# A change to a kernel

A Trainium2 kernel in raw Bass. Each change is traced through the code before it is run; then its result is given, and at the end why.

## The inputs

The reference program's inputs, by name, type and shape:

~~~text
x: float32 [16, 112, 256]
ctx_1024: float32 [16, 375, 256]
mask_Bx1xSxS2_if1: int32 [16, 1, 112, 375]
L0_attn_Wq: float32 [256, 256]
L0_attn_bq: float32 [256]
L0_attn_Wk: float32 [256, 256]
L0_attn_bk: float32 [256]
L0_attn_Wv: float32 [256, 256]
L0_attn_bv: float32 [256]
L0_attn_Wo: float32 [256, 256]
L0_xattn_Wq: float32 [256, 256]
L0_xattn_bq: float32 [256]
L0_xattn_Wk: float32 [256, 256]
L0_xattn_bk: float32 [256]
L0_xattn_Wv: float32 [256, 256]
L0_xattn_bv: float32 [256]
L0_xattn_Wo: float32 [256, 256]
L0_xattn_bo: float32 [256]
L0_ffn_gate_w: float32 [1024, 256]
L0_ffn_up_w: float32 [1024, 256]
L0_ffn_down_w: float32 [256, 1024]
L0_ffn_s_in: float32 [1]
L0_ffn_s_in_down: float32 [1]
~~~

## The kernel

This version passes the check below. Parts that the changes do not touch are left out, as marked.

~~~python
from contextlib import ExitStack
import concourse.bass as bass
from concourse import mybir
FP32, BF16, I32 = mybir.dt.float32, mybir.dt.bfloat16, mybir.dt.int32
RMAX = bass.bass_isa.ReduceOp.max
ALU, ACT, AX = mybir.AluOpType, mybir.ActivationFunctionType, mybir.AxisListType
B, TOK, D = 16, 112, 256
H, DH = 16, 16
KEYS = 375
NKC, KP = 3, 125
FF = 1024
P = 128
NE = D // P
# ... lines 14 to 16 left out
NT = B * TOK // P
# ... lines 18 to 20 left out
HALF = TOK // 2
# ... lines 22 to 26 left out
class Count:
    def __init__(self):
        self.n = 0
    def value(self):
        return self.n
class Links(Count):
# ... lines 33 to 35 left out
    def __call__(self, ins):
        self.n += 1
        ins.then_inc(self.sem, 1)
        self.eng.wait_ge(self.sem, self.value())
def wait(eng, sem, value):
    if isinstance(value, int) and value <= 0:
        return
    eng.wait_ge(sem, value)
def decoder_layer(nc, x, ctx_in, mask, a_wq, a_bq, a_wk, a_bk, a_wv, a_bv, a_wo,
                  c_wq, c_bq, c_wk, c_bk, c_wv, c_bv, c_wo, c_bo,
                  w_gate, w_up, w_down, s_in, s_in_down, out):
    with ExitStack() as stack:
        attention = ExitStack()
        def sb(name, shape, dt=FP32):
            return attention.enter_context(nc.sbuf_tensor(name, shape, dt))
        def keep(name, shape, dt=FP32):
            return stack.enter_context(nc.sbuf_tensor(name, shape, dt))
        def sem(name):
            return stack.enter_context(nc.semaphore(name))
        xsx = keep("xsx", [TOK, B, D + 2])
        xs, mv = xsx[:, :, 0:D], xsx[:, :, D:D + 2]
        identb = keep("identb", [P, P], BF16)
# ... lines 58 to 67 left out
        cq, ck, cv, cwo = (sb(n, [P, NE, D]) for n in ("cq", "ck", "cv", "cwo"))
# ... lines 69 to 77 left out
        def load_mask(sp, b, r):
            halves = mask[b, 0].rearrange("(u t) k -> t u k", u=2)
            for n in range(2):
                sp.dma_start(mask_sb[64 * n:64 * n + HALF, r], halves).then_inc(in_mask[r], 16)
        one = ExitStack()
        def sa(name, shape, dt=FP32):
            return one.enter_context(nc.sbuf_tensor("a_" + name, shape, dt))
        def pa(name, shape, dt=FP32):
            return one.enter_context(nc.psum_tensor("a_" + name, shape, dt))
# ... lines 87 to 96 left out
        v, both = sa("v", [TOK, 4, NPAIR, 3, DH]), sa("both", [TOK, 3, DH])
# ... lines 98 to 119 left out
        LAG, WFIRST, WN = 2, 6, 6
# ... lines 121 to 129 left out
        with nc.Block() as block:
            @block.sync
            def _(sp):
# ... lines 133 to 147 left out
                for dst, bias, rows in ((cbv, c_bv, KP), (cbo, c_bo, TOK)):
                    sp.dma_start(dst[:], bias.unsqueeze(0).to_broadcast([rows, D])).then_inc(ld_c, 16)
# ... lines 150 to 158 left out
            def _(pool):
                pool.memset(identf[:], 0.0).then_inc(s["link_p"], 1)
                pool.memset(identb[:], 0.0).then_inc(s["link_p"], 1)
# ... lines 162 to 211 left out
                for t in range(B + LAG + 1):
# ... lines 213 to 218 left out
                    i, second = (t - WFIRST) // 2, (t - WFIRST) % 2
# ... lines 220 to 228 left out
            def _(dve):
# ... lines 230 to 273 left out
                def residual(b):
                    dve.wait_ge(s["y_ps"], b + 1)
                    dve.wait_ge(s["biased"], b + 1)
                    dve.tensor_tensor(xs[:, b, :], y_ps, xs[:, b, :], ALU.add).then_inc(s["y_read"], 1)
                    dve.wait_ge(s["y_read"], b + 1)
                    link(dve.bn_stats(stats[:, b % 2], xs[:, b, :]))
                    dve.bn_aggr(mv[:, b, :], stats[:, b % 2])
# ... lines 281 to 310 left out
                def weights(t):
# ... lines 312 to 319 left out
                    i, second = (t - WFIRST) // 2, (t - WFIRST) % 2
# ... lines 321 to 337 left out
            def _(act):
# ... lines 339 to 343 left out
                for n, g in enumerate((s_in, s_in_down)):
                    act.dma_start(gs[:, n:n + 1], g.unsqueeze(0).to_broadcast([P, 1])).then_inc(ld_g, 16)
# ... lines 346 to 350 left out
                def weight_copy(n, dst):
                    act.wait_ge(s["w_ps"], n + 1)
                    act.copy(dst[:].rearrange("p a b -> p (a b)"), s_ps[:, n]).then_inc(s["w_sb"], 1)
# ... lines 354 to 357 left out
                for t in range(B + LAG + 1):
                    b = t - LAG
                    if t < B:
                        act.wait_ge(s["xnT_ps"], t + 1)
                        wait(act, s["v_ps"], t - 1)
                        act.copy(xnT[:, t % 2].rearrange("p a t -> p (a t)"), xv_ps[:, 0:NE * TOK]).then_inc(s["xnT"], 1)
# ... lines 364 to 369 left out
                    if 0 <= b < B:
                        act.wait_ge(s["mT_ps"], b + 1)
                        wait(act, s["s2_ps"], b)
                        act.copy(mT[:], mT_ps).then_inc(s["mT"], 1)
                        act.wait_ge(s["s2_ps"], b + 1)
                        wait(act, s["pv"], b)
                        for u in range(2):
                            act.activation(ex[:, 2 * u:2 * u + 2].rearrange("p j g q -> p j (g q)"),
                                           s_ps[0:TOK, 2 * u:2 * u + 2, 0:4 * TOK], ACT.Exp).then_inc(s["exp"], 1)
                    if t < B:
# ... lines 380 to 389 left out
                        if t == 0:
                            act.wait_ge(s["bv_ps"], 1)
                            act.copy(bv_row[:], y_ps).then_inc(s["bv_row"], 1)
                        act.wait_ge(s["v_ps"], t + 1)
                        wait(act, s["pv"], t - 3)
                        act.copy(v[:, t % 4, :, 0:3:2, :], two_heads(v_ps)).then_inc(s["v"], 1)
                    if LAG <= t < B - 1:
                        normal(t + 1)
                    i, second = (t - WFIRST) // 2, (t - WFIRST) % 2
# ... lines 399 to 402 left out
            def _(pe):
                def weight_T(n):
                    pe.wait_ge(ld_w[n], 16)
                    for c in range(NE):
                        for a in range(NE):
                            o = (c * NE + a) * P
                            last = pe.transpose(s_ps[:, n, o:o + P], raw[:, n, a, c * P:(c + 1) * P], identf[:])
                    last.then_inc(s["w_ps"], 1)
# ... lines 411 to 413 left out
                def score_rows(b):
                    pe.wait_ge(s["qz"], b + 1)
                    wait(pe, s["exp"], 2 * b)
                    for j in range(4):
                        pe.matmul(s_ps[0:TOK, j, 0:4 * TOK], aux[32 * j:32 * j + 2],
                                  corner[32 * j:32 * j + 2].rearrange("p g k -> p (g k)"), start=True, stop=False,
                                  skip_group_check=True)
# ... lines 421 to 426 left out
                def score_columns(b):
                    pe.wait_ge(s["mT"], b + 1)
                    for j in range(4):
                        pe.matmul(s_ps[0:TOK, j, 0:4 * TOK], aux[32 * j:32 * j + 3],
                                  mT[32 * j:32 * j + 3].rearrange("p g q -> p (g q)"), start=True, stop=False,
                                  skip_group_check=True)
# ... lines 433 to 439 left out
                def head_outputs(b):
                    pe.wait_ge(s["exp"], 2 * b + 2)
                    pe.wait_ge(s["v"], b + 1)
                    wait(pe, s["oT"], b)
                    for c in range(NE):
                        for n in range(2):
                            for j in range(4):
                                pe.matmul(ho_ps[32 * j:32 * j + 32, c * TOK:(c + 1) * TOK],
                                          v[:, b % 4, 4 * c + j, n:n + 2].rearrange("p s d -> p (s d)"),
                                          ex[:, j, 2 * c + n], start=(c == 0 and n == 0), stop=(n == 1),
                                          skip_group_check=True)
# ... lines 451 to 486 left out
                def value(b):
                    for c in range(NE):
                        last = pe.matmul(v_ps, xnT[:, b % 2, c], wvT[:, c, :], start=(c == 0), stop=(c == NE - 1))
                    last.then_inc(s["v_ps"], 1)
                for t in range(B + LAG + 1):
# ... lines 492 to 502 left out
                    if t < B:
                        if t == 0:
                            pe.wait_ge(s["w_sb"], 2)
# ... lines 506 to 510 left out
                    if t < B:
                        projected(t, 1, wkT)
                        if t == 0:
                            weight_T(3)
                            pe.wait_ge(s["w_sb"], 3)
                        value(t)
                    if t == 0:
                        pe.wait_ge(s["w_sb"], 4)
# ... lines 519 to 523 left out
        def deviations(var_sem, pow_sem, shift_sem):
            with nc.Block() as block:
                @block.vector
                def _(dve):
# ... lines 528 to 532 left out
                def _(pool):
# ... lines 534 to 536 left out
        NPT = NT // 2
        HC = 2 * FF
        HBK, XBK = HC // BLK, 2 * D // BLK
# ... lines 540 to 551 left out
        ctxT = sb("ctxT", [P, 2, NE, KEYS])
        pen = sb("pen", [P, 2, 2, NKC, KP], BF16)
        ones, bv_parts = sb("ones", [P, KP], BF16), sb("bv_parts", [P, D], BF16)
# ... lines 555 to 557 left out
        x_varp, x_rstd, x_shift_t, x_half = (sb(n, [P, NT]) for n in ("x_varp", "x_rstd", "x_sh", "x_half"))
# ... lines 559 to 561 left out
        x_unit, x_t = sb("x_unit", [P, 2 * D]), sb("x_t", [P, 2 * D])
        x_mag, x_r = sb("x_mag", [P, 2 * D], BF16), sb("x_r", [P, 2 * D], BF16)
        x_amax, x_sc, x_su, x_dq, x_inv = (sb("x_" + n, [P, XBK]) for n in ("amax", "sc", "su", "dq", "inv"))
# ... lines 565 to 579 left out
        scores = attention.enter_context(nc.psum_tensor("scores", [P, 4, 512], FP32))
        head_out = attention.enter_context(nc.psum_tensor("head_out", [P, 512], FP32))
        small = attention.enter_context(nc.psum_tensor("small", [P, 512], FP32))
        wide = attention.enter_context(nc.psum_tensor("wide", [P, 2, 512], FP32))
        gate_ps, up_ps = scores[:, 0:2], scores[:, 2:4]
        xT_ps = wide[:, 0].bitcast(BF16)[:, 0:2 * D].rearrange("p (a c t) -> p a c t", a=2, c=NE)
        hT_ps = wide[:, 1].bitcast(BF16).rearrange("p (c t) -> p c t", c=FF // P)
# ... lines 587 to 593 stand in the diff
        def pair_output(h):
            c, j = h // 2 // 4, h // 2 % 4
            return head_out[32 * j:32 * j + 32, c * TOK:(c + 1) * TOK]
        def pair_values(rows, r, kc, h):
            return v[0:rows, r, kc, h // 2, h % 2:h % 2 + 2, :].rearrange("p s d -> p (s d)")
        def blocks(ap):
            return ap.rearrange("p (n s) -> p n s", s=BLK)
        def spread(ap, n):
            return ap.unsqueeze(2).to_broadcast([P, n, BLK])
# ... lines 603 to 612 left out
        def pair_begun(n):
            return next((p for p in range(NPT - 1) if last_batch(p) + 2 == n), None)
        def in_turn(b):
            return (b, b % 2, b // 2) if 0 <= b < B else None
        WT = 6
        def values_read(b):
            return 3 * b + 3
        s = {n: sem("c_" + n) for n in (
# ... lines 621 to 627 stand in the diff
        stored = [sem(f"stored{r}") for r in range(2)]
        with nc.Block() as block:
            @block.sync
            def _(sp):
                for n in range(B + 2):
                    if n + 1 >= 2 and n + 1 < B:
                        wait(sp, s["ctxT_ps"], n)
                        load_context(sp, n + 1, (n + 1) % 2)
                        wait(sp, s["pen"], n)
# ... lines 637 to 650 left out
            def _(dve):
# ... lines 652 to 655 left out
                def value_bias():
                    rest = cbv
                    for n in range(3):
                        link(dve.tensor_copy(bv_part[:], rest[:]))
                        last = dve.tensor_copy(bv_parts[32 * n:32 * n + 1, :], bv_part[32 * n:32 * n + 1, :])
                        if n < 2:
                            link(dve.tensor_tensor(bv_rest[:], rest[:], bv_part[:], ALU.subtract))
                            rest = bv_rest
                    last.then_inc(s["bv_parts"], 1)
                dve.memset(x_half[:], -0.5)
                dve.tensor_scalar(g6[:], gs[:], 1.0 / FP4_MAX, None, ALU.mult)
                link(dve.tensor_scalar(rg[:], gs[:], 1.0 + 2.0 ** -22, None, ALU.mult))
                link(dve.reciprocal(rg[:], rg[:]))
                dve.tensor_scalar(g6_x[:], g6[:, 0:1].to_broadcast([P, XBK]), 1.0, None, ALU.mult)
# ... lines 670 to 676 stand in the diff
                    dve.tensor_reduce(negmax[0:KP, :],
                                      scores[0:KP, :, 0:4 * TOK].rearrange("p j (h t) -> p t j h", h=4),
                                      AX.XY, ALU.max, negate=True).then_inc(s["max"], 1)
                def head_sum(q, kc, u):
                    b, r, _ = q
                    half = slice(u * HALF, (u + 1) * HALF)
                    wait(dve, s["exp"], 6 * b + 2 * kc + 2)
                    link(dve.tensor_reduce(den[0:KP, kc, half], ex2[0:KP, kc, :, half, :].rearrange("p g t s -> p t g s"),
                                           AX.XY, ALU.add))
                def inverse(q, kc):
                    b, r, _ = q
                    dve.reciprocal(rden[0:KP, kc, :], den[0:KP, kc, :]).then_inc(s["rden"], 1)
                def penalty(q):
                    b, r, half = q
                    wait(dve, in_mask[r], 32 * half + 32)
                    wait(dve, s["s_ps"], 3 * b - 3)
                    dve.tensor_scalar(pen[:, r], mask_sb[:, r].rearrange("t u (p c) -> t u c p", c=NKC), 0, PEN,
                                      ALU.is_equal, ALU.mult).then_inc(s["pen"], 1)
                def residual(q):
                    b, r, _ = q
                    wait(dve, s["y_ps"], b + 1)
                    wait(dve, s["biased"], b + 1)
                    dve.tensor_tensor(xs[:, b, :], small[0:TOK, 0:D], xs[:, b, :], ALU.add).then_inc(s["x2"], 1)
                def x_statistics(p):
                    dve.wait_ge(x_in[p], 16 * sum(tile // 2 == p for _, _, tile, _, _ in pieces()))
                    for t in (2 * p, 2 * p + 1):
                        last = dve.bn_stats(x_stat[:, t, :], xt[:, t, :])
                    link(last)
                def x_variance(p):
                    for t in (2 * p, 2 * p + 1):
                        last = dve.bn_aggr(x_mv[:, t, :], x_stat[:, t, :])
                    link(last)
                    dve.tensor_scalar(x_varp[:, 2 * p:2 * p + 2], x_mv[:, 2 * p:2 * p + 2, 1], EPS, None, ALU.add
                                      ).then_inc(s["x_var"], 1)
                def x_shift(p):
                    dve.wait_ge(s["x_rstd"], p + 1)
                    dve.scalar_tensor_tensor(out=x_shift_t[:, 2 * p:2 * p + 2], in0=x_mv[:, 2 * p:2 * p + 2, 0], scalar=-1.0,
                                             in1=x_rstd[:, 2 * p:2 * p + 2], op0=ALU.mult, op1=ALU.mult
                                             ).then_inc(s["x_shift"], 1)
                def x_block_max(p):
                    dve.wait_ge(s["x_norm"], 2 * p + 2)
                    dve.tensor_reduce(x_amax[:], blocks(x_unit[:]), AX.X, ALU.max,
                                      apply_absolute_value=True).then_inc(s["x_amax"], 1)
                def x_inverse(p):
                    dve.wait_ge(s["x_dq"], p + 1)
                    wait(dve, s["x_t"], p)
                    dve.reciprocal(x_inv[:], x_dq[:]).then_inc(s["x_inv"], 1)
                def x_shifted(p):
                    dve.wait_ge(s["x_mag"], p + 1)
                    dve.scalar_tensor_tensor(out=x_t[:], in0=x_mag[:], scalar=FP4_SHIFT, in1=x_t[:],
                                             op0=ALU.max, op1=ALU.add).then_inc(s["x_sum"], 1)
                def x_rounded(p):
                    dve.wait_ge(s["x_sum"], p + 1)
                    wait(dve, s["x_q"], p)
                    link(dve.scalar_tensor_tensor(out=x_r[:], in0=x_mag[:], scalar=FP4_SHIFT, in1=x_t[:],
                                                  op0=ALU.max, op1=ALU.subtract))
                    dve.tensor_scalar(x_r[:], x_r[:], FP4_MAX, -FP4_MAX, ALU.min, ALU.max).then_inc(s["x_r"], 1)
# ... lines 734 to 766 left out
                def output(p):
                    dve.wait_ge(s["d_ps"], p + 1)
                    wait(dve, stored[p % 2], 16 * (p // 2))
                    dve.scalar_tensor_tensor(out=ores[:, p % 2], in0=y_ps, scalar=alpha[:, 2:3],
                                             in1=xt[:, 2 * p:2 * p + 2, :], op0=ALU.mult, op1=ALU.add
# ... lines 772 to 825 stand in the diff
                for k in range(1, NPT + 1):
                    scales(k - 1)
                    if k < NPT:
                        hidden(k, 0)
                    if k >= 3:
                        output(k - 3)
                    if k == 1:
                        x_inverse(NPT - 2)
                        x_statistics(NPT - 1)
# ... lines 835 to 852 left out
            def _(act):
                def half_exp(q, kc, i):
                    b, r, _ = q
                    wait(act, s["sm_ps"], 6 * b + 2 * kc + i + 1)
                    wait(act, s["pv"], 3 * b + kc - 2)
                    act.activation(ex2[0:KP, kc, 4 * i:4 * i + 4].rearrange("p (j m) t s -> p j m s t", m=NE),
                                   scores[0:KP, 2 * i:2 * i + 2, 0:4 * TOK].rearrange("p j (m s t) -> p j m s t", m=NE, s=2),
                                   ACT.Exp).then_inc(s["exp"], 1)
# ... lines 861 to 864 left out
                def input_copy(q):
                    b, r, _ = q
                    wait(act, s["xnT_ps"], b + 1)
                    wait(act, s["q_ps"], b - 1)
                    act.copy(xnT[:, r].rearrange("p a t -> p (a t)"), small[:, 0:NE * TOK]).then_inc(s["small_read"], 1)
                def context_copy(q):
                    b, r, _ = q
                    wait(act, s["ctxT_ps"], b + 1)
                    wait(act, s["v_ps"], b - 1)
                    act.copy(ctxT[:, r], wide[:, :, 0:KEYS]).then_inc(s["wide_read"], 1)
                def values(q):
                    b, r, _ = q
                    wait(act, s["v_ps"], b + 1)
                    wait(act, s["pv"], 3 * b - 3)
                    act.copy(v[0:KP, r, :, :, 0:3:2, :].rearrange("p k n s d -> p (k n) s d"),
                             wide[0:KP].rearrange("p a b -> p (a b)")[:, 0:NKC * D].rearrange("p (n s d) -> p n s d", s=2, d=DH)
                             ).then_inc(s["wide_read"], 1)
                def queries(q):
                    b, r, _ = q
                    wait(act, s["q_ps"], b + 1)
                    wait(act, s["qz"], b - 1)
                    for m in range(NE):
# ... lines 887 to 895 stand in the diff
                    wait(act, s["y_ps"], b - 1)
                    act.copy(oT[:, r].rearrange("p g t -> p (g t)"), head_out[:, 0:NE * TOK]).then_inc(s["oT"], 1)
                def keys(q, m):
                    b, r, _ = q
                    wait(act, s["k_ps"], 2 * b + m + 1)
                    wait(act, s["s_ps"], 3 * b - 3)
                    last = act.activation(kT[:, r, m], wide[:, m, 0:KEYS], ACT.Identity, bias=cbk[:, m:m + 1])
                    if m == NE - 1:
                        last.then_inc(s["wide_read"], 1)
                def x_normal(p):
                    act.wait_ge(s["x_shift"], p + 1)
                    wait(act, s["x_t"], p)
                    for a in range(2):
                        t = 2 * p + a
                        act.activation(x_unit[:, a * D:(a + 1) * D], xt[:, t, :], ACT.Identity,
                                       bias=x_shift_t[:, t:t + 1], scale=x_rstd[:, t:t + 1]).then_inc(s["x_norm"], 1)
                def x_magnitude(p):
                    act.wait_ge(s["x_t"], p + 1)
                    wait(act, s["x_r"], p)
                    act.activation(x_mag[:], x_t[:], ACT.Abs, scale=FP4_SHIFT).then_inc(s["x_mag"], 1)
                def input_T_copy(p):
                    act.wait_ge(s["xT_ps"], p + 1)
                    wait(act, s["up_ps"], 2 * p)
                    act.copy(xT[:], xT_ps).then_inc(s["xT"], 1)
# ... lines 920 to 929 left out
                def hidden_T_copy(p, a):
                    act.wait_ge(s["hT_ps"], 2 * p + a + 1)
                    wait(act, s["d_ps"], p)
                    act.copy(hT[:, a], hT_ps).then_inc(s["hT"], 1)
                normal(0)
                for n in range(-1, B):
                    new, now, old = in_turn(n + 1), in_turn(n), in_turn(n - 1)
                    second, third = pair_begun(n - 1), pair_begun(n - 2)
                    if now:
# ... lines 939 to 964 stand in the diff
                    if n + 2 < B:
                        normal(n + 2)
                input_T_copy(0)
# ... lines 968 to 970 left out
                x_normal(NPT - 2)
# ... lines 972 to 993 left out
            def _(pool):
                link = Links(pool, s["link_p"])
                def normalise(q, kc):
                    b, r, _ = q
                    wait(pool, s["rden"], 3 * b + kc + 1)
                    over = rden[0:KP, kc, :].unsqueeze(1).unsqueeze(3).to_broadcast([KP, NPAIR, TOK, 2])
                    pool.tensor_tensor(ex2[0:KP, kc], ex2[0:KP, kc], over, ALU.mult).then_inc(s["prob"], 1)
                def own_queries(q):
                    b, r, _ = q
# ... lines 1003 to 1007 left out
                def output_bias(q):
                    b, r, _ = q
                    pool.wait_ge(s["xn"], b + 1)
                    pool.tensor_tensor(xs[:, b, :], xs[:, b, :], cbo[:], ALU.add).then_inc(s["biased"], 1)
                def x_deviation(p):
                    pool.wait_ge(s["x_var"], p + 1)
                    c = slice(2 * p, 2 * p + 2)
                    pool.tensor_tensor(x_rstd[:, c], x_varp[:, c], x_half[:, c], ALU.pow).then_inc(s["x_rstd"], 1)
                def x_scales(p):
                    pool.wait_ge(s["x_amax"], p + 1)
                    wait(pool, s["x_inv"], p)
                    link(pool.tensor_tensor(x_sc[:], x_amax[:], g6_x[:], ALU.mult))
                    link(pool.tensor_scalar(x_sc[:], x_sc[:], FP8_MAX, None, ALU.min))
                    link(pool.tensor_scalar(x_sm[:], x_sc[:], FP8_TINY, FP8_SHIFT, ALU.max, ALU.mult))
                    link(pool.tensor_tensor(x_su[:], x_sc[:], x_sm[:], ALU.add))
                    wait(pool, s["x_q"], p)
                    link(pool.tensor_tensor(x_sc8[:], x_su[:], x_sm[:], ALU.subtract))
                    link(pool.tensor_scalar(x_dq[:], x_sc8[:], FP8_STEP, None, ALU.max))
                    pool.tensor_tensor(x_dq[:], x_dq[:], rg_x[:], ALU.mult).then_inc(s["x_dq"], 1)
                def x_units(p):
                    pool.wait_ge(s["x_inv"], p + 1)
                    wait(pool, s["x_r"], p)
                    pool.tensor_tensor(blocks(x_t[:]), blocks(x_unit[:]), spread(x_inv[:], XBK), ALU.mult).then_inc(s["x_t"], 1)
                def x_product(p):
                    pool.wait_ge(s["x_r"], p + 1)
                    pool.tensor_tensor(blocks(qx[:, 2 * p:2 * p + 2, :].rearrange("p a d -> p (a d)")), blocks(x_r[:]),
                                       spread(x_sc8[:], XBK), ALU.mult).then_inc(s["x_q"], 1)
# ... lines 1035 to 1046 left out
                    for a in range(2):
                        c, bs = slice(a * FF, (a + 1) * FF), slice(a * HBK // 2, (a + 1) * HBK // 2)
                        pool.tensor_tensor(blocks(qv[:, p % 2, c]), blocks(r16[:, c]), spread(sc8[:, p % 2, bs], HBK // 2),
                                           ALU.mult).then_inc(s["qh"], 1)
# ... lines 1051 to 1075 stand in the diff
                        product(k - 2)
                    if k - 1 < NPT:
                        units(k - 1)
                    if k == 1:
                        x_units(NPT - 2)
                        x_deviation(NPT - 1)
                    if k == 2:
                        x_product(NPT - 2)
                    if k == 3:
                        x_scales(NPT - 1)
                    if k == 4:
                        x_units(NPT - 1)
                    if k == 5:
# ... lines 1089 to 1111 stand in the diff
                            last = pe.matmul(scores[0:KP, j % 2 * 2 + j // 2, m * 2 * TOK:(m + 1) * 2 * TOK],
                                             kT[rows, r, m, kc * KP:(kc + 1) * KP],
                                             qz[rows, r, m].rearrange("p s t -> p (s t)"),
                                             start=False, stop=False, skip_group_check=True)
                    last.then_inc(s["s_ps"], 1)
                def less_max(q, kc):
                    b, r, _ = q
                    wait(pe, s["max"], 3 * b + kc + 1)
                    for j in range(4):
                        last = pe.matmul(scores[0:KP, j, 0:4 * TOK], identb[0:KP, 0:KP],
                                         negmax[0:KP, :].unsqueeze(1).to_broadcast([KP, 4, TOK]),
                                         start=False, stop=True, skip_group_check=True)
                        if j % 2:
                            last.then_inc(s["sm_ps"], 1)
                def head_outputs(q, kc, chunk):
                    b, r, _ = q
                    if chunk == 0:
                        wait(pe, s["prob"], 3 * b + kc + 1)
# ... lines 1130 to 1135 stand in the diff
                            last = pe.matmul(pair_output(h), pair_values(KP, r, kc, h), ex2[0:KP, kc, j % 2 * 4 + j // 2 * 2 + chunk, :, n],
                                             start=(kc == 0 and chunk == 0 and n == 0),
                                             stop=(kc == NKC - 1 and n == 1), skip_group_check=True)
                    if chunk == NE - 1:
                        last.then_inc(s["pv"], 1)
                def input_T(q):
                    b, r, _ = q
                    wait(pe, s["xn"], b + 1)
                    small_free()
                    acts.n += 1
                    for c in range(NE):
                        last = pe.transpose(small[:, c * TOK:(c + 1) * TOK], xn[:, r, c * P:(c + 1) * P],
                                            identf[0:TOK, 0:TOK])
                    last.then_inc(s["xnT_ps"], 1)
                def query(q):
                    small_free()
                    acts.n += 1
                    for m in range(NE):
                        for c in range(NE):
                            last = pe.matmul(small[:, m * TOK:(m + 1) * TOK], cq[:, c, m * P:(m + 1) * P],
# ... lines 1156 to 1163 stand in the diff
                            src = q_w[:, n, j * D + half * P:j * D + (half + 1) * P]
                        else:
                            m, c = half * 4 + j // 2, j % 2
                            src = q_w[:, n, c * FF + m * P:c * FF + (m + 1) * P]
                        last = pe.transpose(wT_ps(i)[:, j * P:(j + 1) * P], src, identb[:])
                    last.then_inc(s["wT_ps"], 1)
                def context_T(q):
                    b, r, half = q
                    wait(pe, in_ctx[r], 16 * half + 16)
                    wide_free()
                    for c in range(NE):
                        for kc in range(NKC):
# ... lines 1176 to 1188 stand in the diff
                    out = wide[0:KP, kc // 2, (kc % 2) * D:(kc % 2 + 1) * D]
                    pe.matmul(out, ones[0:65, :], bv_parts[0:65, :], start=True, stop=False)
                    for c in range(NE):
                        last = pe.matmul(out, ctxT[:, q[1], c, kc * KP:(kc + 1) * KP], cv[:, c, :],
                                         start=False, stop=(c == NE - 1))
                    if kc == NKC - 1:
                        last.then_inc(s["v_ps"], 1)
                def project(q):
                    b, r, _ = q
# ... lines 1198 to 1204 left out
                def x_T(p):
                    pe.wait_ge(s["x_q"], p + 1)
                    wait(pe, s["xT"], p)
                    if p == 0:
                        wait(pe, s["wide_read"], wide_uses.value())
# ... lines 1210 to 1213 left out
                def gate(p, a):
# ... lines 1215 to 1217 left out
                    if n == 0:
                        pe.wait_ge(s["exp"], 6 * B - 1)
# ... lines 1220 to 1225 left out
                def up(p, a):
                    n = 2 * p + a
                    if n == 0:
                        pe.wait_ge(s["exp"], 6 * B)
# ... lines 1230 to 1242 left out
                def down(p, a):
                    pe.wait_ge(s["hT"], 2 * p + a + 1)
                    if a == 0:
                        wait(pe, s["out"], p)
                        if p == 0:
                            small_free()
                    for c in range(FF // P):
                        last = pe.matmul(y_ps[:, a, :], hT[:, a, c, :], downT[:, c, :],
                                         start=(c == 0), stop=(c == FF // P - 1))
                    if a == 1:
# ... lines 1253 to 1303 stand in the diff
                x_T(0)
                head_outputs(final, 1, 0)
                head_outputs(final, 1, 1)
# ... lines 1307 to 1350 left out
~~~

## The check

Each version is built for the chip and then run in the instruction-level simulator with its race detector on. The run must end, and the outputs must be finite and agree with the reference within bounds. A version can fail by a data race, a semaphore race, a deadlock, NaN or inf, wrong values, a read of memory that it has not written, or a refusal by the build. The simulator fills memory that was never written with NaN and refuses most reads of bytes that still belong to an earlier tile.

## Change 1, to the kernel above

~~~diff
--- before.py
+++ after.py
@@ -587,7 +587,7 @@
         y_ps = small[:].rearrange("p (a d) -> p a d", a=2)
         b_amax, b_sc, b_su, b_dq = (head_out[:, n * HBK:(n + 1) * HBK] for n in range(4))
         def wT_ps(i):
-            return scores[:, i % 4].bitcast(BF16)
+            return (scores[:, 0], head_out[:], small[:], head_out[:], small[:], small[:])[i].bitcast(BF16)
         def weight_half(i):
             dst = (gateT, upT, downT)[i // 2][:].rearrange("p a b -> p (a b)")
             return dst[:, i % 2 * FF:(i % 2 + 1) * FF]
@@ -621,7 +621,7 @@
             "xn", "biased", "pen", "xnT_ps", "small_read", "q_ps", "qz",
             "ctxT_ps", "wide_read", "k_ps", "v_ps", "s_ps", "max", "sm_ps", "exp", "rden", "prob",
             "pv", "oT", "y_ps", "x2", "wT_ps", "link_d", "link_p",
-            "bv_parts", "w_act", "w_dve", "consts", "x_var", "x_rstd", "x_shift", "x_norm", "x_amax", "x_dq", "x_inv", "x_t", "x_mag", "x_sum", "x_r", "x_q",
+            "bv_parts", "w_sb", "consts", "x_var", "x_rstd", "x_shift", "x_norm", "x_amax", "x_dq", "x_inv", "x_t", "x_mag", "x_sum", "x_r", "x_q",
             "xT_ps", "xT", "gate_ps", "up_ps", "silu", "hidden", "inv", "t", "mag", "clipped", "qh",
             "hT_ps", "hT", "d_ps", "out")}
         x_in = [sem(f"x_in{p}") for p in range(NPT)]
@@ -670,7 +670,7 @@
                 dve.tensor_scalar(rg_x[:], rg[:, 0:1].to_broadcast([P, XBK]), 1.0, None, ALU.mult).then_inc(s["consts"], 1)
                 def weight_piece(i):
                     dve.wait_ge(s["wT_ps"], i + 1)
-                    dve.tensor_copy(weight_half(i), wT_ps(i)).then_inc(s["w_dve"], 1)
+                    dve.tensor_copy(weight_half(i), wT_ps(i)).then_inc(s["w_sb"], 1)
                 def key_max(q, kc):
                     b, r, _ = q
                     wait(dve, s["s_ps"], 3 * b + kc + 1)
@@ -772,54 +772,61 @@
                                              ).then_inc(s["out"], 1)
                 for n in range(-1, B):
                     new, now, old, older = (in_turn(n + i) for i in (1, 0, -1, -2))
-                    first, second, third = pair_begun(n), pair_begun(n - 1), pair_begun(n - 2)
+                    first, second, third, fourth = (pair_begun(n - i) for i in range(4))
                     if old:
                         head_sum(old, 2, 0)
                     if now:
                         key_max(now, 0)
+                    if older:
+                        residual(older)
+                    if new:
+                        penalty(new)
+                    if second is not None:
+                        x_shift(second)
                     if old:
                         head_sum(old, 2, 1)
                         inverse(old, 2)
-                    if older:
-                        residual(older)
-                    if second is not None:
-                        x_shift(second)
-                    if now:
+                    if n < 0:
+                        value_bias()
+                        weight_piece(0)
+                    if now:
+                        head_sum(now, 0, 0)
                         key_max(now, 1)
-                        head_sum(now, 0, 0)
-                        head_sum(now, 0, 1)
-                        inverse(now, 0)
-                    if first is not None:
-                        x_statistics(first)
+                    if n == 0:
+                        weight_piece(1)
                     if second is not None:
                         x_block_max(second)
                     if third is not None:
-                        x_shifted(third)
-                    if now:
+                        x_inverse(third)
+                    if fourth is not None:
+                        x_shifted(fourth)
+                    if now:
+                        head_sum(now, 0, 1)
+                        inverse(now, 0)
                         head_sum(now, 1, 0)
                         key_max(now, 2)
+                    if n == 0:
+                        weight_piece(2)
+                        weight_piece(3)
+                    if n in (1, 2):
+                        weight_piece(n + 3)
+                    if first is not None:
+                        x_statistics(first)
+                        x_variance(first)
+                    if fourth is not None:
+                        x_rounded(fourth)
+                    if now:
                         head_sum(now, 1, 1)
                         inverse(now, 1)
-                    if new:
-                        penalty(new)
-                    if n < 0:
-                        value_bias()
-                    if first is not None:
-                        x_variance(first)
-                    if second is not None:
-                        x_inverse(second)
-                    if third is not None:
-                        x_rounded(third)
-                    if n < 0:
-                        for i in range(1, WT, 2):
-                            weight_piece(i)
                 final = in_turn(B - 1)
                 head_sum(final, 2, 0)
                 head_sum(final, 2, 1)
                 inverse(final, 2)
                 residual(in_turn(B - 2))
                 x_shift(NPT - 2)
+                x_shifted(NPT - 3)
                 hidden(0, 0)
+                x_rounded(NPT - 3)
                 hidden(0, 1)
                 x_block_max(NPT - 2)
                 residual(final)
@@ -887,9 +894,6 @@
                         last = act.activation(qT[:, r, m], small[:, m * TOK:(m + 1) * TOK],
                                               ACT.Identity, bias=cbq[:, m:m + 1])
                     last.then_inc(s["small_read"], 1)
-                def weight_piece(i):
-                    act.wait_ge(s["wT_ps"], i + 1)
-                    act.copy(weight_half(i), wT_ps(i)).then_inc(s["w_act"], 1)
                 def output_copy(q):
                     b, r, _ = q
                     wait(act, s["pv"], 3 * b + 3)
@@ -939,26 +943,23 @@
                         half_exp(now, 0, 0)
                         half_exp(now, 0, 1)
                         values(now)
+                    if second is not None:
+                        x_normal(second)
                     if new:
                         input_copy(new)
                         context_copy(new)
+                    if now:
+                        half_exp(now, 1, 0)
+                        half_exp(now, 1, 1)
                     if third is not None:
                         x_magnitude(third)
-                    if second is not None:
-                        x_normal(second)
-                    if now:
-                        half_exp(now, 1, 0)
-                        half_exp(now, 1, 1)
                     if new:
                         queries(new)
-                        keys(new, 0)
                     if old:
                         output_copy(old)
                     if new:
+                        keys(new, 0)
                         keys(new, 1)
-                    if n < 0:
-                        for i in range(0, WT, 2):
-                            weight_piece(i)
                     if now:
                         half_exp(now, 2, 0)
                         half_exp(now, 2, 1)
@@ -1051,25 +1052,27 @@
                 pool.wait_ge(s["consts"], 1)
                 for n in range(-1, B):
                     new, now, old = in_turn(n + 1), in_turn(n), in_turn(n - 1)
-                    first, second, third = pair_begun(n), pair_begun(n - 1), pair_begun(n - 2)
+                    begun, earlier, earliest = pair_begun(n - 1), pair_begun(n - 2), pair_begun(n - 4)
+                    if begun is not None:
+                        x_deviation(begun)
+                    if earliest is not None:
+                        x_product(earliest)
+                    if earlier is not None:
+                        x_scales(earlier)
                     if old:
                         normalise(old, 2)
+                    if earlier is not None:
+                        x_units(earlier)
                     if now:
                         normalise(now, 0)
-                    if second is not None:
-                        x_scales(second)
                     if new:
                         own_queries(new)
                         output_bias(new)
                     if now:
                         normalise(now, 1)
-                    if second is not None:
-                        x_units(second)
-                    if third is not None:
-                        x_product(third)
-                    if first is not None:
-                        x_deviation(first)
+                x_deviation(NPT - 2)
                 normalise(in_turn(B - 1), 2)
+                x_product(NPT - 3)
                 x_scales(NPT - 2)
                 for k in range(1, NPT + 2):
                     if k >= 2:
@@ -1089,23 +1092,26 @@
                         x_product(NPT - 1)
             @block.tensor
             def _(pe):
-                acts, projects, wide_uses = Count(), Count(), Count()
+                acts, projects, wide_uses, pieces_read = Count(), Count(), Count(), Count()
                 def small_free():
                     wait(pe, s["small_read"], acts.value())
                     wait(pe, s["x2"], projects.value())
+                    wait(pe, s["w_sb"], pieces_read.value())
                 def wide_free():
                     wait(pe, s["wide_read"], wide_uses.value())
                     wide_uses.n += 1
+                def penalties(q, kc, i):
+                    b, r, _ = q
+                    wait(pe, s["exp"], 6 * b + 2 * kc - 1 + i)
+                    for u in range(2):
+                        for n in range(2):
+                            bank = scores[0:KP, 2 * i + n, 0:4 * TOK].rearrange("p (a t) -> p a t", t=TOK)
+                            pe.matmul(bank[:, :, u * HALF:(u + 1) * HALF], pen[64 * n:64 * n + HALF, r, u, kc, :],
+                                      identb[64 * n:64 * n + HALF, 64 * n:64 * n + HALF].unsqueeze(1).to_broadcast([HALF, 4, HALF]),
+                                      start=(u == 0), stop=False, skip_group_check=True)
                 def score(q, kc):
                     b, r, _ = q
-                    for i in range(2):
-                        wait(pe, s["exp"], 6 * b + 2 * kc - 1 + i)
-                        for u in range(2):
-                            for n in range(2):
-                                bank = scores[0:KP, 2 * i + n, 0:4 * TOK].rearrange("p (a t) -> p a t", t=TOK)
-                                pe.matmul(bank[:, :, u * HALF:(u + 1) * HALF], pen[64 * n:64 * n + HALF, r, u, kc, :],
-                                          identb[64 * n:64 * n + HALF, 64 * n:64 * n + HALF].unsqueeze(1).to_broadcast([HALF, 4, HALF]),
-                                          start=(u == 0), stop=False, skip_group_check=True)
+                    penalties(q, kc, 1)
                     for m in range(NE):
                         for j in range(4):
                             rows = slice(32 * j, 32 * j + 32)
@@ -1130,6 +1136,8 @@
                         wait(pe, s["wide_read"], values_read(b))
                         if kc == 0:
                             wait(pe, s["oT"], b)
+                            if b == 0:
+                                pe.wait_ge(s["w_sb"], 4)
                     for n in range(2):
                         for j in range(4):
                             h = chunk * HM + 2 * j + n
@@ -1156,8 +1164,11 @@
                                              xnT[:, q[1], c, :], start=(c == 0), stop=(c == NE - 1))
                     last.then_inc(s["q_ps"], 1)
                 def weight_T(i):
-                    if i >= 4:
-                        pe.wait_ge(s["w_dve"] if i % 2 else s["w_act"], (i - 4) // 2 + 1)
+                    if i == 3:
+                        pe.wait_ge(s["w_sb"], 2)
+                    if i in (2, 4, 5):
+                        small_free()
+                        pieces_read.n = i + 1
                     n, half = i // 2, i % 2
                     for j in range(FF // P):
                         if n < 2:
@@ -1176,13 +1187,13 @@
                             last = pe.transpose(wide[:, c, kc * KP:(kc + 1) * KP],
                                                 ctx_sb[:, r, kc, c * P:(c + 1) * P], identf[0:KP, 0:KP])
                     last.then_inc(s["ctxT_ps"], 1)
-                def key(q, m):
-                    if m == 0:
+                def key(q, m, c):
+                    if m == 0 and c == 0:
                         wide_free()
-                    for c in range(NE):
-                        last = pe.matmul(wide[:, m, 0:KEYS], ck[:, c, m * P:(m + 1) * P],
-                                         ctxT[:, q[1], c, :], start=(c == 0), stop=(c == NE - 1))
-                    last.then_inc(s["k_ps"], 1)
+                    last = pe.matmul(wide[:, m, 0:KEYS], ck[:, c, m * P:(m + 1) * P],
+                                     ctxT[:, q[1], c, :], start=(c == 0), stop=(c == NE - 1))
+                    if c == NE - 1:
+                        last.then_inc(s["k_ps"], 1)
                 def value(q, kc):
                     if kc == 0:
                         wide_free()
@@ -1253,51 +1264,63 @@
                         last.then_inc(s["d_ps"], 1)
                 for n in range(-1, B):
                     new, now, old = in_turn(n + 1), in_turn(n), in_turn(n - 1)
+                    if n == 0:
+                        weight_T(0)
+                        pe.wait_ge(s["w_sb"], 1)
+                        pe.wait_ge(s["pen"], 1)
+                        pe.wait_ge(s["bv_parts"], 1)
+                        penalties(now, 0, 0)
                     if now:
                         wait(pe, s["qz"], n + 1)
-                        wait(pe, s["pen"], n + 1)
                         wait(pe, s["wide_read"], wide_uses.value())
-                        if n == 0:
-                            pe.wait_ge(s["w_act"], WT // 2)
-                            pe.wait_ge(s["w_dve"], WT // 2)
-                            pe.wait_ge(s["bv_parts"], 1)
                         score(now, 0)
                         value(now, 0)
                         value(now, 1)
+                    if old:
+                        head_outputs(old, 1, 0)
+                    if now:
                         less_max(now, 0)
                         value(now, 2)
+                    if n == 0:
+                        weight_T(1)
+                    if now:
+                        penalties(now, 1, 0)
                     if old:
-                        head_outputs(old, 1, 0)
                         head_outputs(old, 1, 1)
                     if now:
                         score(now, 1)
                     if new:
                         input_T(new)
                         context_T(new)
-                    if n < 0:
-                        for i in range(4):
-                            weight_T(i)
-                    if new:
                         query(new)
                     if now:
                         less_max(now, 1)
-                    if new:
-                        key(new, 0)
                     if old:
                         head_outputs(old, 2, 0)
+                        head_outputs(old, 2, 1)
+                    if now:
+                        penalties(now, 2, 0)
+                    if new:
+                        key(new, 0, 0)
+                    if n == 0:
+                        weight_T(3)
                     if now:
                         score(now, 2)
-                    if old:
-                        head_outputs(old, 2, 1)
                     if new:
-                        key(new, 1)
-                    if n < 0:
-                        for i in range(4, WT):
-                            weight_T(i)
+                        key(new, 0, 1)
+                        key(new, 1, 0)
+                        key(new, 1, 1)
+                    if n == 0:
+                        weight_T(2)
+                    if n in (1, 2):
+                        weight_T(n + 3)
                     if now:
                         less_max(now, 2)
                         head_outputs(now, 0, 0)
                         head_outputs(now, 0, 1)
+                    if now and new:
+                        wait(pe, s["pen"], n + 2)
+                        penalties(new, 0, 0)
                     if old:
                         project(old)
                 final = in_turn(B - 1)
~~~

### Trace

1. Hunks in diff order.
   - `wT_ps(i)`: the staging bank moves from `scores[:, i % 4]` to `scores[:, 0]`, `head_out`, `small`, `head_out`, `small`, `small` for i = 0..5.
   - Semaphores: `w_act` and `w_dve` go, `w_sb` comes.
   - DVE `weight_piece`: now increments `w_sb`; all six pieces run on this engine.
   - DVE loop: reordered. Piece 0 is at n = -1, pieces 1, 2, 3 at n = 0, and pieces 4, 5 at n = 1, 2. The x chain is spread over `first`..`fourth`, and its tail gains `x_shifted` and `x_rounded` of NPT-3.
   - ACT: `weight_piece` removed; `x_normal`, `keys` and `half_exp` reordered.
   - Pool: x steps moved to `begun`, `earlier`, `earliest`; the tail gains `x_deviation(NPT - 2)` and `x_product(NPT - 3)`.
   - PE helpers: `pieces_read` joins `small_free`; `penalties` is split out of `score`; `head_outputs` waits `w_sb` 4 for b = 0; `weight_T` gets new waits; `key` is split by c.
   - PE loop: `weight_T` calls placed at n = 0, 1, 2 in the order 0, 1, 3, 2, 4, 5; the first `penalties` is issued early.

2. Operand shapes. Each staging bank is [P, 512] fp32, viewed as 1024 bf16 columns. Eight transposes of 128 columns fill it exactly, and `weight_half(i)` is `FF` = 1024 wide. DVE reads PSUM and writes bf16 to SBUF, which the Trainium skill's PSUM page allows. The transposes write in aligned pairs with unit step. Nothing is refused here.

3. Piece 0. PE at n = 0 runs `weight_T(0)` into `scores[:, 0]`, making `wT_ps` 1. DVE at n = -1 waits `s["wT_ps"], i + 1` = 1, copies, and `w_sb` becomes 1. PE then does `pe.wait_ge(s["w_sb"], 1)` before `penalties(now, 0, 0)` overwrites banks 0 and 1. Does this close a cycle? DVE has already passed `penalty` and `value_bias` in program order, and PE's n = -1 work needs neither piece. It closes, with `pen` and `bv_parts` both waited on as well.

4. Piece 1. `weight_T(1)` writes `head_out` after `value(now, 2)` at n = 0; `wT_ps` becomes 2. No `head_outputs` has run in this block, since `old` is None. DVE `weight_piece(1)` stands after `key_max(now, 1)` and waits for 2. PE issues `weight_T(1)` before `score(now, 1)`, so DVE can reach the copy without a cycle. `w_sb` becomes 2.

5. Pieces 2 and 3, where PE and DVE orders may differ. PE at n = 0 has, after `key(new, 0, 0)`:
   `weight_T(3)`, then `score(now, 2)`, `key(new, 0, 1)`, `key(new, 1, 0)`, `key(new, 1, 1)`, then `weight_T(2)`.
   Every call ends in `last.then_inc(s["wT_ps"], 1)`. The values are therefore: `weight_T(0)` 1, `weight_T(1)` 2, `weight_T(3)` 3, `weight_T(2)` 4.
   DVE, after `key_max(now, 2)`, runs `weight_piece(2)` and then `weight_piece(3)`. Their waits are `wT_ps` >= 3 and >= 4.
   Piece 2 reads `wT_ps(2)` = `small[:]`, while the third increment belongs to the transposes into `head_out`. Its wait therefore covers the wrong writer.

6. Question: does another wait order `weight_T(2)` before that read? DVE's preceding waits at n = 0 are `exp` up to 4, `s_ps` up to 3, `wT_ps` 2 for piece 1, `in_mask` 32 and its own `link_d`. `s_ps` 3 comes from `score(now, 2)`, which PE issues before `weight_T(2)`. `exp` 4 comes from `half_exp(now, 1, 1)`, fed by `less_max(now, 1)`, earlier still. `head_sum(now, 0, 1)` needs only `exp` 2. No wait of DVE up to this copy depends on anything after `weight_T(2)`. The reverse order is not enforced either: `weight_T(2)` calls `small_free()` with `pieces_read` still 0, so it does not wait for `w_sb` 3.
   The TensorE write of `small` and the VectorE read of `small` are thus unordered, in the same bank and quadrants. The Trainium skill's PSUM page calls such concurrent access a `PSUM_COLLISION`.

7. What else stands in `small` then? `query(new)` wrote columns 0:224 (2 * 112), and ACT `queries(new)` reads them. `weight_T(2)` waits for that through `small_read`, so the transposes can come noticeably late. If DVE runs early it copies query values and whatever the rest of the bank holds. If it runs late it finds the right bytes, but only by timing: `key_max` over four banks is long, and PE may finish meanwhile. The value 3 itself does not prove the write under either timing.
   The increments of `wT_ps` all come from PE in order, so no competing increments meet the wait; this is a data race rather than a semaphore race.

8. Piece 3: the wait for 4 covers both `weight_T(3)` and `weight_T(2)`, so its read of `head_out` is safe. `weight_T(3)` itself waits `w_sb` 2, after piece 1 was read. `head_outputs(now, 0, 0)` waits `w_sb` 4, so `head_out` is free. Pieces 4 and 5 at n = 1, 2 wait 5 and 6, matching PE order; `pieces_read.n = i + 1` gives 5 and 6 to later `small_free` calls. These close.

9. Split penalties. `penalties(now, 1, 0)` for b = 0 waits `exp` 1, and i = 1 inside `score` waits `exp` 2: the half-exponentials that read banks 0-1 and 2-3. The early `penalties(new, 0, 0)` for b = 1 waits `exp` 6 - 1 = 5 and `pen` 2. `exp` 5 implies `sm_ps` 5, hence `max` 3, so the reads of banks 0-1 are done. In the middle (b = 8) it is 47, the fifth of batch 7's six. For b = 15 it is 89; at n = 15 `new` is None and nothing extra is issued.

10. x chain. With NT = 14 and NPT = 7, and `last_batch` taken as the batch of a pair's last token (its definition is left out), pairs 0..5 begin at n = 4, 6, 8, 11, 13, 15. At n = 8 Pool runs `x_product(0)` before `x_scales(1)`, whose `x_q` 1 wait is thereby met; DVE `x_inverse(1)` and Pool `x_units(1)` share that trip, and `x_rounded(1)` at n = 9 needs `x_q` 1. Pair 4's `x_shifted`, `x_rounded` and `x_product` fall past n = 15 and appear in the tails, as does pair 5's `x_deviation`. No cycle shows in the printed lines.

11. Weighing. The only fault found is in step 5: the third `wT_ps` increment comes from `weight_T(3)`, while `weight_piece(2)` takes it for `weight_T(2)`. The missing order holds on every schedule, even when the timing happens to give right bytes. A read of unwritten columns or wrong gate/up weights could follow on an early read. The forecast is a data race on that PSUM bank at n = 0.

Verdict before the run: it fails with a data race (chance of passing: 5 in 100).

### Result

The version failed with a data race.

~~~text
PsumBankConflict: PSUM bank conflict (core 0): DVE READ(small) and the earlier PE WRITE(small) both use PSUM bank 5, partitions 0-31, and nothing orders them: the earlier instruction is PE instruction #1331 and engine DVE is only synchronized with PE instructions through #1320.
Prior Instruction I-5104 :  PE Matmult out=[dt.bfloat16@small_set+896:[[1024, 128], [1, 128]]] in=[dt.bfloat16@identb_set:[[128, 128], [1, 128]], dt.bfloat16@q_w_set+3840:[[6144, 128], [1, 128]]] start_tensor_calc=True stop_tensor_calc=True is_transpose=True tile_size=(128, 128) tile_position=(0, 0)  update:S[c_wT_ps]++1
Current Instruction I-2826 : DVE TensorCopy wait:S[c_wT_ps]>=3 out=[dt.bfloat16@upT_set:[[2048, 128], [1, 1024]]] in=[dt.bfloat16@small_set:[[1024, 128], [1, 1024]]]  update:S[c_w_sb]++1
~~~

## Trying a fix

Step 5 found it: DVE's `TensorCopy` waits `c_wT_ps` >= 3, while the PE write of `small`, instruction #1331, belongs to `weight_T(2)` and ends with the fourth increment. DVE is synchronized only through #1320. Piece 2 has to wait for 4, keeping both issue orders.

~~~diff
--- before.py
+++ after.py
@@ -670,5 +670,5 @@
                 dve.tensor_scalar(rg_x[:], rg[:, 0:1].to_broadcast([P, XBK]), 1.0, None, ALU.mult).then_inc(s["consts"], 1)
                 def weight_piece(i):
-                    dve.wait_ge(s["wT_ps"], i + 1)
+                    dve.wait_ge(s["wT_ps"], 4 if i == 2 else i + 1)
                     dve.tensor_copy(weight_half(i), wT_ps(i)).then_inc(s["w_sb"], 1)
                 def key_max(q, kc):
~~~

The fourth increment follows `weight_T(2)`, so both staged banks are complete before piece 2 is copied. Piece 2 still supplies `w_sb` 3 and piece 3 supplies 4, so the bank releases keep their counts. No cycle shows: `small_free()` before `weight_T(2)` needs `queries(new)` but no later DVE work, and `w_sb` 4 is awaited only afterwards. The remaining risk is a second fault in the reordered x chain or in left-out lines. Chance of passing: 84 in 100.

The patched version passed the check.

The pass confirms that count 4 for piece 2 orders the copy out of `small` after `weight_T(2)`, and that no further fault shows in the simulator; the patched version was not run on a chip. It cures the fault with only the order that the read needs. Piece 3 already waited for 4, so nothing is given up. DVE's order is another place: piece 3 first, waiting 3, then piece 2, waiting 4, with `pieces_read` 4 for piece 2.

## Why change 1 failed

A count does not prove what the producing engine issues after the increments that it includes, so a wait for `i + 1` covers piece `i` only if that piece is among the first `i + 1` that PE completes. Piece 3 meets this in the new order, and piece 2 does not. Before the change PE ran `weight_T` from 0 to 5, which protected the DVE wait. On a chip, the Trainium skill's PSUM page says, overlapping access raises `PSUM_COLLISION` and corrupts reads; an early copy puts wrong values in `upT`.

The trace in hindsight. Step 5 decided it by listing the `wT_ps` values against PE's call order, and step 6 rightly ruled out every other wait.

Step 11 is loose in one phrase: "wrong gate/up weights". Only piece 2 is misordered, and `weight_half(2)` indexes `(gateT, upT, downT)[1]`, so only `upT` is at risk. The other counts hold when redone: exp 5, 47 and 89; pairs beginning at n = 4, 6, 8, 11, 13, 15.

Step 10 rested on the left-out `last_batch`. The patched version retains the split `penalties` and the x chain, so its pass shows that the simulator accepts the arrangements of steps 9 and 10; the failing run stopped before showing it.

To carry over. When instructions that share one counting semaphore are reordered on the producing engine, write out which piece each increment completes and check, piece by piece, that the count the consumer waits for includes the piece that it reads.
